# A change to a kernel

A Trainium2 kernel in raw Bass. Each change is traced through the code before it is run; then its result is given, and at the end why.

## The inputs

From the reference program:

~~~python
kernel_name = 'mk_seq_preln_d1_jaxref_r4_8f208d'
~~~

The reference program's inputs, by name, type and shape:

~~~text
L0_attn_x: float32 [2, 2048, 256]
L0_attn_W: float32 [256, 1024]
L0_attn_b: float32 [1024]
L0_attn_input_bias: float32 [256]
L0_attn_scale: float32 [256]
L0_ffn_ln_gamma: float32 [256]
L0_ffn_ln_beta: float32 [256]
L0_ffn_fc1_q: int32 [256, 1024]
L0_ffn_fc1_scales: float32 [2, 1024]
L0_ffn_fc1_bias: float32 [1024]
L0_ffn_fc2_q: int32 [1024, 256]
L0_ffn_fc2_scales: float32 [8, 256]
L0_ffn_fc2_bias: float32 [256]
~~~

## The kernel

This version passes the check below. Parts that the changes do not touch are left out, as marked.

~~~python
from contextlib import ExitStack
import concourse.bass as bass
from concourse import mybir
F32 = mybir.dt.float32
F32R = mybir.dt.float32r
I32 = mybir.dt.int32
ALU = mybir.AluOpType
ACT = mybir.ActivationFunctionType
P = 128
SEQS, STEPS, D = 2, 2048, 256
GATES, F = 4 * D, 1024
T = 512
TT = T // P
CHUNKS = SEQS * STEPS // T
KD = D // P
KF = F // P
GJ = GATES // P
CAP = 10.0
EPS_N, EPS_RMS, EPS_LN = 1e-6, 1e-8, 1e-5
ZERO_POINT = 128.0
GATE_ORDER = [0, 1, 2, 3, 6, 7, 4, 5]
Z_SOONER = [0, 1, 4, 5, 2, 3, 6, 7]
I_TILES, F_TILES, Z_TILES, O_TILES = (0, 1), (2, 3), (4, 5), (6, 7)
COL_B, COL_IB, COL_GAMMA, COL_BETA, COL_B1 = 0, GJ, GJ + KD, GJ + 2 * KD, GJ + 3 * KD
COLS = COL_B1 + KF
XBUFS = 5
YBUFS = 4
TINY = 2.0 ** -60
IDLE_PASSES = 16
def at(c, per, k):
    return per * c + k
def tile_of(c, j):
    return Z_SOONER[j] if c == 3 else j
def exists(c):
    return 0 <= c < CHUNKS
def layer(nc, x, w_gates, cols, scale_row, fc1_q, fc1_scale_cols, fc2_q, fc2_scales, b2_row, out):
    x_view = x.rearrange("s (c t p) d -> s c p t d", t=TT, p=P)
    out_view = out.rearrange("s (c t p) d -> s c p t d", t=TT, p=P)
    with ExitStack() as ctx:
        def sb(name, shape, dt=F32):
            return ctx.enter_context(nc.sbuf_tensor(name, shape, dt))
        def ps(name, shape):
            return ctx.enter_context(nc.psum_tensor(name, shape, F32))
        def sem(name):
            return ctx.enter_context(nc.semaphore(name))
        wg_hi = sb("wg_hi", [P, KD, GATES], F32R)
        wg_lo = sb("wg_lo", [P, KD, GATES], F32R)
# ... lines 48 to 51 left out
        wg_raw = sb("wg_raw", [P, KD, GATES])
# ... lines 53 to 69 left out
        rows = sb("rows", [P, XBUFS, TT, D])
        xn = sb("xn", [P, TT, D])
# ... lines 72 to 84 left out
        bn1 = sb("bn1", [P, TT, 6])
        mv1 = sb("mv1", [P, TT, 2])
        ve1 = sb("ve1", [P, 2, TT])
        nm1 = sb("nm1", [P, 2, TT])
        r1 = sb("r1", [P, 2, TT])
        nr1 = sb("nr1", [P, 2, TT])
# ... lines 91 to 100 left out
        minus_half = sb("minus_half", [P, TT])
# ... lines 102 to 104 left out
        def z_bank(u):
            return z_ps[:, u].rearrange("p n d -> p (n d)")
        def gate_bank(c, j):
            if c == 1 and j in Z_TILES:
                return z_bank(j - Z_TILES[0])
            if c == 3 and j < 4:
                return mm_ps[:, 2 + j % 2]
            return mm_ps[:, (j + 2) % 4 if c == 2 or (c == 1 and j in O_TILES) else j % 4]
        def fc1_bank(c, j):
            if c == 0 and j in (4, 5):
                return z_bank(j - 4)
            return mm_ps[:, j % 4 if c > 0 else j % 6]
        def fc2_out(c, n):
            if c == CHUNKS - 1 and n == TT - 1:
                return mm_ps[:, 0, 0:D]
            return z_ps[:, n // 2, n % 2]
        def xt(c):
            if c == 1:
                return [y_hi[:, 0:KD], y_lo[:, 0:KD]]
            return [y_more[:, 0:KD], y_more[:, KD:2 * KD]] if c == 3 else [xt_hi[:], xt_lo[:]]
        def y_high_of(c, j):
            if c != CHUNKS - 2:
                return y_hi[:, j]
            return (wg_hi if j < 4 else wg_lo)[:, j % 4 // 2, j % 2 * T:j % 2 * T + T]
        def y_low_of(c, j):
            if c != CHUNKS - 2:
                return y_lo[:, j]
            if j < 4:
                return (xt_hi if j < 2 else xt_lo)[:, j % 2]
            return y_more[:, j - 4]
        ident_ready, half_ready, zeros_ready = sem("ident_ready"), sem("half_ready"), sem("zeros_ready")
        wg_in = [sem(f"wg_in{k}") for k in range(KD)]
        q1_in, q2_in, s1_in, s2_in, col_in, row_in, b2_in = (sem(n) for n in (
            "q1_in", "q2_in", "s1_in", "s2_in", "col_in", "row_in", "b2_in"))
        bias_ready, b2_halved, carry_zeroed = sem("bias_ready"), sem("b2_halved"), sem("carry_zeroed")
        wg_split_hi, wg_split_lo = sem("wg_split_hi"), sem("wg_split_lo")
        w1_scaled, w1_rounded, w1_ready = sem("w1_scaled"), sem("w1_rounded"), sem("w1_ready")
        unit_step, ratio_step, share_ready = sem("unit_step"), sem("ratio_step"), sem("share_ready")
        ratio_spread, share_spread = sem("ratio_spread"), sem("share_spread")
        w2_scaled, w2_rounded, w2_ready = (sem(n) for n in ("w2_scaled", "w2_rounded", "w2_ready"))
        w1_negated = sem("w1_negated")
        beta_w1, b1_ready = sem("beta_w1"), sem("b1_ready")
        x_half_landed = sem("x_half_landed")
        x_landed = [sem(f"x_landed{b}") for b in range(XBUFS)]
        out_landed = [sem(f"out_landed{u}") for u in range(2)]
        ln1_stat, ln1_r, xn_done = sem("ln1_stat"), sem("ln1_r"), sem("xn_done")
        xt_ready, xt_hi_done, xt_lo_done = sem("xt_ready"), sem("xt_hi_done"), sem("xt_lo_done")
        pre_done, gate_done = sem("pre_done"), sem("gate_done")
        i_ready, iz_ready = sem("i_ready"), sem("iz_ready")
        max_done, den_done, num_done, carried = (sem(n) for n in ("max_done", "den_done", "num_done", "carried"))
        denom_ready, recip_done = sem("denom_ready"), sem("recip_done")
        oc_ready = sem("oc_ready")
        newton_done, h_done, ht_ready = sem("newton_done"), sem("h_done"), sem("ht_ready")
        sq_done, ms_ready, rrms_ready = sem("sq_done"), sem("ms_ready"), sem("rrms_ready")
        hs_done, x1_done = sem("hs_done"), sem("x1_done")
        ln2_stat, ln2_r, g_done = sem("ln2_stat"), sem("ln2_r"), sem("g_done")
        base_r, base_done = sem("base_r"), sem("base_done")
        biased = [sem(f"biased{u}") for u in range(2)]
        gt_ready, gt_hi_done, gt_lo_done = sem("gt_ready"), sem("gt_hi_done"), sem("gt_lo_done")
        fc1_done, silu_done = sem("fc1_done"), sem("silu_done")
        y_hi_done, y_lo_done = sem("y_hi_done"), sem("y_lo_done")
        fc2_done, final_done = sem("fc2_done"), sem("final_done")
        block = ctx.enter_context(nc.Block())
        @block.sync
        def _(sp):
            def load_x(c):
                if c >= XBUFS:
                    for u in range(2):
                        sp.wait_ge(out_landed[u], at(c - XBUFS, 16, 16))
                sp.dma_start(rows[:, c % XBUFS], x_view[c % SEQS, c // SEQS]).then_inc(x_landed[c % XBUFS], 16)
            sp.dma_start(rows[:, 0, 0:2], x_view[0, 0, :, 0:2]).then_inc(x_half_landed, 16)
            sp.dma_start(wg_raw[:, 0], w_gates[0:P, :]).then_inc(wg_in[0], 16)
            sp.dma_start(col[:], cols).then_inc(col_in, 16)
            load_x(1)
            load_x(2)
            sp.dma_start(q1[:], fc1_q.rearrange("(k p) f -> p k f", p=P)).then_inc(q1_in, 16)
            sp.dma_start(scale_bc[:], scale_row.partition_broadcast(P)).then_inc(row_in, 16)
            sp.dma_start(q2[:], fc2_q.rearrange("(k p) f -> p k f", p=P)).then_inc(q2_in, 16)
            sp.wait_ge(wg_split_lo, KD)
            sp.dma_start(s2, fc2_scales.partition_broadcast(P)).then_inc(s2_in, 16)
            sp.dma_start(b2_bc[:], b2_row.partition_broadcast(P)).then_inc(b2_in, 16)
            load_x(3)
            load_x(4)
            for c in range(CHUNKS):
                for u in range(2 if c < CHUNKS - 1 else 1):
                    sp.wait_ge(final_done, at(c, 2, u + 1))
                    sp.dma_start(out_view[c % SEQS, c // SEQS, :, 2 * u:2 * u + 2],
                                 rows[:, c % XBUFS, 2 * u:2 * u + 2]).then_inc(out_landed[u], 16)
                if exists(c + XBUFS):
                    load_x(c + XBUFS)
            c = CHUNKS - 1
            for n in range(2, TT):
                sp.wait_ge(final_done, at(c, 2, n))
                sp.dma_start(out_view[c % SEQS, c // SEQS, :, n], rows[:, c % XBUFS, n]).then_inc(out_landed[1], 16)
            sp.wait_ge(out_landed[0], 16 * CHUNKS)
            sp.wait_ge(out_landed[1], 16 * (CHUNKS + 1))
        @block.tensor
        def _(pe):
            def three_passes(dst, w_pair, w_at, a_pair, a_at, start, stop):
                (wh, wl), (ah, al) = w_pair, a_pair
                pe.matmul(dst, wh[w_at], ah[a_at], start=start, stop=False)
                pe.matmul(dst, wh[w_at], al[a_at], start=False, stop=False)
                return pe.matmul(dst, wl[w_at], ah[a_at], start=False, stop=stop)
            def gates(c, tiles):
                x_hi, x_lo = xt(c)
                for j in tiles:
                    if c == 1 and j in Z_TILES:
                        pe.wait_ge(w1_scaled, 1)
                    elif c == 1 and j in O_TILES:
                        pe.wait_ge(gate_done, at(1, 8, j - 5))
                    elif c == 3 and j < 2:
                        pe.wait_ge(gate_done, at(2, 8, j + 5))
                    elif c == 3 and j < 4:
                        pe.wait_ge(silu_done, at(0, 8, j + 1))
                    elif c == 3 and j < 6:
                        pe.wait_ge(silu_done, at(0, 8, j + 3))
                    elif j >= 4:
                        pe.wait_ge(gate_done, at(c, 8, j - 3))
                    elif c >= 3:
                        pe.wait_ge(silu_done, at(c - 3, 8, j + 5))
                    elif c == 2 and j < 2:
                        pe.wait_ge(gate_done, at(1, 8, j + 3))
                    elif c >= 1:
                        pe.wait_ge(gate_done, at(c - 1, 8, j + 5))
                    dst = gate_bank(c, j)
                    f = slice(GATE_ORDER[tile_of(c, j)] * P, GATE_ORDER[tile_of(c, j)] * P + P)
                    if j > 0:
                        for k in range(KD):
                            ins = three_passes(dst, (wg_hi, wg_lo), (slice(None), k, f), (x_hi, x_lo),
                                               (slice(None), k), k == 0, k == KD - 1)
                        ins.then_inc(pre_done, 1)
                        continue
                    for k in range(KD):
                        pe.wait_ge(xt_hi_done, at(c, 2, k + 1))
                        pe.matmul(dst, wg_hi[:, k, f], x_hi[:, k], start=(k == 0), stop=False)
                        pe.matmul(dst, wg_lo[:, k, f], x_hi[:, k], start=False, stop=False)
                    for k in range(KD):
                        pe.wait_ge(xt_lo_done, at(c, 2, k + 1))
                        ins = pe.matmul(dst, wg_hi[:, k, f], x_lo[:, k], start=False, stop=(k == KD - 1))
                    ins.then_inc(pre_done, 1)
            def first_two_gates():
                x_hi, x_lo = xt(0)
                f = [slice(GATE_ORDER[j] * P, GATE_ORDER[j] * P + P) for j in range(2)]
                for k in range(KD):
                    pe.wait_ge(xt_hi_done, k + 1)
                    pe.wait_ge(wg_split_hi, k + 1)
                    for j in range(2):
                        pe.matmul(gate_bank(0, j), wg_hi[:, k, f[j]], x_hi[:, k], start=(k == 0), stop=False)
                    pe.wait_ge(wg_split_lo, k + 1)
                    for j in range(2):
                        pe.matmul(gate_bank(0, j), wg_lo[:, k, f[j]], x_hi[:, k], start=False, stop=False)
# ... lines 256 to 293 left out
            def fc2_block(c, n, k):
                dst, rows_of = fc2_out(c, n), slice(n * P, n * P + P)
                hi, lo = y_high_of(c, k)[:, rows_of], y_low_of(c, k)[:, rows_of]
                pe.matmul(dst, hi, w2_hi[:, k], start=(k == 0), stop=False)
                pe.matmul(dst, hi, w2_lo[:, k], start=False, stop=False)
                return pe.matmul(dst, lo, w2_hi[:, k], start=False, stop=(k == KF - 1))
            def fc2(c, tiles, blocks=range(KF)):
                for n in tiles:
                    u = n // 2
                    if n % 2 == 0:
                        pe.wait_ge(final_done, at(c - 1, 2, u + 1))
                    for k in blocks:
                        if n == 0:
                            pe.wait_ge(y_lo_done, at(c, 8, k + 1))
                        ins = fc2_block(c, n, k)
                    if blocks[-1] == KF - 1 and (n % 2 or (c == CHUNKS - 1 and n == 2)):
                        ins.then_inc(fc2_done, 1)
# ... lines 311 to 323 left out
            def fc2_both(c):
                for k in range(KF):
                    for u in range(2):
                        if k == 0:
                            pe.wait_ge(final_done, at(c - 1, 2, u + 1))
                        if u == 0:
                            pe.wait_ge(y_lo_done, at(c, 8, k + 1))
                        fc2_block(c, 2 * u, k)
            def x_turned(c):
                pe.wait_ge(xn_done, at(c, 4, 4))
                for k in range(KD):
                    if c in (1, 2):
                        pe.wait_ge(xt_lo_done, at(c - 1, 2, k + 1))
                    elif c == 3:
                        pe.wait_ge(hs_done, at(0, 4, 2 * k + 2))
                    elif c > 3:
                        pe.wait_ge(gt_lo_done, at(c - 3, 2, k + 1))
                    for n in range(TT):
                        ins = pe.transpose(t_ps[:, k, n * P:(n + 1) * P], xn[:, n, k * P:(k + 1) * P], ident[:])
                    ins.then_inc(xt_ready, 1)
            def g_turned(c):
                pe.wait_ge(g_done, at(c, 4, 4))
                for k in range(KD):
                    if c == 0:
                        pe.wait_ge(xt_lo_done, at(3, 2, k + 1))
                    else:
                        pe.wait_ge(hs_done, at(c, 4, 2 * k + 2))
                    for n in range(TT):
                        ins = pe.transpose(t_ps[:, k, n * P:(n + 1) * P], g[:, n, k * P:(k + 1) * P], ident[:])
                    ins.then_inc(gt_ready, 1)
# ... lines 354 to 366 left out
            def shifted_bias(tiles):
                pe.wait_ge(w1_scaled, KD)
                for j in tiles:
                    for k in range(KD):
                        f = slice(j * P, (j + 1) * P)
                        ins = pe.matmul(z_ps[:, 1, 0, j:j + 1], w1_f[:, f] if k else w1_hi[:, 0, f].bitcast(F32),
                                        col[:, COL_BETA + k:COL_BETA + k + 1], start=(k == 0), stop=(k == KD - 1))
                if tiles[-1] == KF - 1:
                    ins.then_inc(beta_w1, 1)
            def idle_passes(count):
                for _ in range(count):
                    pe.matmul(mm_ps[:, 3], gt_hi[:, 0, 0:P], gt_hi[:, 0], start=True, stop=True)
            def spread(of):
                for j in range(KF):
                    ins = pe.transpose(z_bank(j // 4)[:, j % 4 * P:j % 4 * P + P], of[:, j:j + 1].to_broadcast([P, P]),
                                       ident[:])
                return ins
# ... lines 384 to 386 left out
            for n in range(TT):
                pe.wait_ge(xn_done, n + 1)
                for k in range(KD):
                    ins = pe.transpose(t_ps[:, k, n * P:(n + 1) * P], xn[:, n, k * P:(k + 1) * P], ident[:])
                    if n == TT - 1:
                        ins.then_inc(xt_ready, 1)
            first_two_gates()
            gates(0, range(2, 6))
# ... lines 395 to 461 left out
        def _(act):
            def capped(c):
                return xn[:].rearrange("p t d -> p (t d)").rearrange("p (k m) -> p k m", m=T) if c == 3 else rec[c % 2][:, 1]
            def gates(c, tiles):
                s = c % 2
                for j in tiles:
                    if c >= 2 and j == (2 if c == 3 else 0):
                        act.wait_ge(h_done, at(c - 2, 1, 1))
                    act.wait_ge(pre_done, at(c, 8, j + 1))
                    m = tile_of(c, j)
                    bias, tile = gate_bias[:, m:m + 1], gate_bank(c, j)
                    if m in I_TILES:
                        ins = act.activation(capped(c)[:, m], tile, ACT.Tanh, bias=bias, scale=1.0 / CAP)
                    elif m in F_TILES:
                        ins = act.activation(f_gate[:, s, m - 2], tile, ACT.Sigmoid, bias=bias, scale=-1.0)
                    elif m in Z_TILES:
                        ins = act.activation(rec[s][:, 2, m - 4], tile, ACT.Tanh, bias=bias)
                    else:
                        ins = act.activation(o_gate[:, s, m - 6], tile, ACT.Sigmoid, bias=bias)
                    ins.then_inc(gate_done, 1)
            def exp_i(c):
                act.wait_ge(gate_done, at(c, 8, 2))
                act.activation(rec[c % 2][:, 1], capped(c), ACT.Exp, scale=CAP).then_inc(i_ready, 1)
            def reciprocal(c):
                r = rec[c % 2][:, 1]
                act.wait_ge(denom_ready, at(c, 1, 1))
                act.activation(r, rec[c % 2][:, 0], ACT.Ln).then_inc(recip_done, 1)
                act.wait_ge(recip_done, at(c, 2, 1))
                act.activation(r, r, ACT.Exp, scale=-1.0).then_inc(recip_done, 1)
            def x_normalised(c, tiles=range(TT)):
                act.wait_ge(ln1_r, at(c, 2, 2))
                act.wait_ge(xt_ready, at(c - 1, 2, 2))
                if c == 4:
                    act.wait_ge(i_ready, at(3, 1, 1))
                for n in tiles:
                    act.activation(xn[:, n], rows[:, c % XBUFS, n], ACT.Identity, bias=nr1[:, c % 2, n:n + 1],
                                   scale=r1[:, c % 2, n:n + 1]).then_inc(xn_done, 1)
            def x_high(c):
                if c == 2:
                    act.wait_ge(pre_done, at(0, 8, 8))
                elif c == 4:
                    act.wait_ge(pre_done, at(2, 8, 8))
                elif c >= 5:
                    act.wait_ge(pre_done, at(c - 1, 8, 8))
                for k in range(KD):
                    act.wait_ge(xt_ready, at(c, 2, k + 1))
                    act.activation(xt(c)[0][:, k], t_ps[:, k], ACT.Copy).then_inc(xt_hi_done, 1)
            def g_high(c):
                for k in range(KD):
                    act.wait_ge(gt_ready, at(c, 2, k + 1))
                    act.activation(gt_hi[:, k], t_ps[:, k], ACT.Copy,
                                   scale=col[:, COL_GAMMA + k:COL_GAMMA + k + 1]).then_inc(gt_hi_done, 1)
            def square_sums(c):
                for n in range(TT):
                    if n % 2 == 0:
                        act.wait_ge(ht_ready, at(c, 2, n // 2 + 1))
                    act.activation(g[:, n], t_ps[:, n // 2, n % 2 * D:n % 2 * D + D], ACT.Square,
                                   accum_out=sumsq[:, c % 2, n:n + 1]).then_inc(sq_done, 1)
            def g_normalised(c):
                act.wait_ge(ln2_r, at(c, 2, 2))
                for n in range(TT):
                    act.activation(g[:, n], rows[:, c % XBUFS, n], ACT.Identity, bias=nr2[:, 1, n:n + 1],
                                   scale=r2[:, 1, n:n + 1]).then_inc(g_done, 1)
            def silu_alone(c, tiles):
                for j in tiles:
                    act.wait_ge(fc1_done, at(c, 8, j + 1))
                    if c >= 1 or j >= YBUFS:
                        act.wait_ge(y_lo_done, at(c, 8, j + 1 - YBUFS))
                    act.activation(y[:, j % YBUFS], fc1_bank(c, j), ACT.Silu, bias=b1_all[:, j:j + 1],
                                   scale=unit[:, j:j + 1]).then_inc(silu_done, 1)
            def silu(c, tiles):
                for j in tiles:
                    act.wait_ge(fc1_done, at(c, 8, j + 1))
                    if c >= 1 or j >= YBUFS:
                        act.wait_ge(y_lo_done, at(c, 8, j + 1 - YBUFS))
                    act.activation(y[:, j % YBUFS], fc1_bank(c, j), ACT.Silu, bias=b1_all[:, j:j + 1],
                                   scale=unit[:, j:j + 1]).then_inc(silu_done, 1)
                    act.wait_ge(silu_done, at(c, 8, j + 1))
                    act.activation(y_high_of(c, j), y[:, j % YBUFS], ACT.Copy).then_inc(y_hi_done, 1)
            act.dma_start(rows[:, 0, 2:TT], x_view[0, 0, :, 2:TT]).then_inc(x_landed[0], 16)
            act.dma_start(wg_raw[:, 1], w_gates[P:2 * P, :]).then_inc(wg_in[1], 16)
            act.preload_act_table_set("sigmoid_and_others")
            for k in range(KD):
                act.wait_ge(wg_in[k], 16)
                act.activation(wg_hi[:, k], wg_raw[:, k], ACT.Copy).then_inc(wg_split_hi, 1)
            x_high(0)
            act.wait_ge(bias_ready, 3)
            gates(0, I_TILES)
            act.preload_act_table_set("natural_log_exp_and_others")
            exp_i(0)
            act.preload_act_table_set("sigmoid_and_others")
            gates(0, F_TILES)
            gates(0, range(4, 6))
            x_high(1)
            gates(0, range(6, GJ))
            x_normalised(2)
            gates(1, I_TILES)
            act.preload_act_table_set("natural_log_exp_and_others")
# ... lines 560 to 566 left out
            act.wait_ge(w1_scaled, 1)
            act.activation(w1_hi[:, 1], w1_f, ACT.Copy).then_inc(w1_rounded, 1)
            x_normalised(3)
            gates(2, range(2, 5))
            x_high(3)
# ... lines 572 to 576 left out
            for u in range(2):
                half = slice(u * KF // 2, (u + 1) * KF // 2)
                act.activation(w2_hi[:, half], w2_f[:, half], ACT.Copy).then_inc(w2_rounded, 1)
            act.preload_act_table_set("natural_log_exp_and_others")
            exp_i(2)
# ... lines 582 to 585 left out
            for j in range(2):
                act.wait_ge(silu_done, at(0, 8, j + 1))
                act.activation(y_hi[:, j], y[:, j], ACT.Copy).then_inc(y_hi_done, 1)
            silu(0, range(2, 4))
            silu_alone(0, range(4, KF))
            square_sums(1)
            gates(3, range(2, 4))
            for j in range(4, KF):
                act.wait_ge(silu_done, at(0, 8, j + 1))
                act.activation(y_hi[:, j], y[:, j % YBUFS], ACT.Copy).then_inc(y_hi_done, 1)
            act.preload_act_table_set("sigmoid_and_others")
            gates(3, range(4, GJ))
# ... lines 598 to 644 left out
            reciprocal(7)
            act.preload_act_table_set("silu_and_others")
            silu(6, range(0, 2))
            square_sums(7)
            silu(6, range(2, KF))
            g_normalised(7)
            g_high(7)
            silu(7, range(KF))
        @block.vector
        def _(dve):
            def ln1_sums(c):
                b = c % XBUFS
                if c == 0:
                    dve.wait_ge(x_half_landed, 16)
                else:
                    dve.wait_ge(x_landed[b], at(c // XBUFS, 16, 16))
                for n in range(TT):
                    if c == 0 and n == 2:
                        dve.wait_ge(x_landed[0], 16)
                    dve.bn_stats(bn1[:, n], rows[:, b, n]).then_inc(ln1_stat, 1)
            def ln1_means(c):
                s = c % 2
                dve.wait_ge(ln1_stat, at(c, 10, TT))
                for n in range(TT):
                    dve.bn_aggr(mv1[:, n], bn1[:, n]).then_inc(ln1_stat, 1)
                dve.wait_ge(ln1_stat, at(c, 10, 2 * TT))
                if c >= 2:
                    dve.wait_ge(ln1_r, at(c - 2, 2, 2))
                dve.tensor_scalar(ve1[:, s], mv1[:, :, 1], EPS_LN, None, ALU.add).then_inc(ln1_stat, 1)
                dve.tensor_scalar(nm1[:, s], mv1[:, :, 0], -1.0, None, ALU.mult).then_inc(ln1_stat, 1)
            def ln1(c):
                ln1_sums(c)
                ln1_means(c)
            def x_normalised(c):
                dve.wait_ge(ln1_r, at(c, 2, 2))
                if c >= 1:
                    dve.wait_ge(xt_ready, at(c - 1, 2, 2))
                for n in range(TT):
                    dve.tensor_scalar(xn[:, n], rows[:, c % XBUFS, n], r1[:, c % 2, n:n + 1], nr1[:, c % 2, n:n + 1],
                                      ALU.mult, ALU.add).then_inc(xn_done, 1)
            def x_low(c):
                for k in range(KD):
                    dve.wait_ge(xt_hi_done, at(c, 2, k + 1))
                    dve.tensor_tensor(xt(c)[1][:, k], t_ps[:, k], xt(c)[0][:, k].bitcast(F32), ALU.subtract
                                      ).then_inc(xt_lo_done, 1)
            def g_low(c):
                for k in range(KD):
                    dve.wait_ge(gt_hi_done, at(c, 2, k + 1))
                    dve.scalar_tensor_tensor(out=gt_lo[:, k], in0=t_ps[:, k],
                                             scalar=col[:, COL_GAMMA + k:COL_GAMMA + k + 1],
                                             in1=gt_hi[:, k].bitcast(F32), op0=ALU.mult, op1=ALU.subtract
                                             ).then_inc(gt_lo_done, 1)
            def maximum(c, blocks):
                s = c % 2
                dve.wait_ge(i_ready, at(c, 1, 1))
                dve.wait_ge(gate_done, at(c, 8, 6 if c == 3 else 4))
                if c >= 2:
                    dve.wait_ge(ht_ready, at(c - 2, 2, 2))
                    dve.wait_ge(carried, at(c - 2, 2, 2))
                else:
                    dve.wait_ge(carry_zeroed, 2)
                for k in blocks:
                    dve.tensor_tensor_scan(rec[s][:, 0, k], f_gate[:, s, k], rec[s][:, 1, k], carry[:, s, 0, k:k + 1],
                                           ALU.mult, ALU.max).then_inc(max_done, 1)
            def denominators(c, blocks):
                s = c % 2
                dve.wait_ge(iz_ready, at(c, 1, 1))
                for k in blocks:
                    dve.tensor_tensor_scan(rec[s][:, 1, k], f_gate[:, s, k], rec[s][:, 1, k], carry[:, s, 1, k:k + 1],
                                           ALU.mult, ALU.add).then_inc(den_done, 1)
            def divisor(c):
                s = c % 2
                dve.wait_ge(max_done, at(c, 2, 2))
                dve.wait_ge(den_done, at(c, 2, 2))
                dve.tensor_copy(carry[:, s, 0:2], rec[s][:, 0:2, :, T - 1]).then_inc(carried, 1)
                dve.wait_ge(carried, at(c, 2, 1))
                dve.scalar_tensor_tensor(out=rec[s][:, 0], in0=rec[s][:, 0], scalar=EPS_N, in1=rec[s][:, 1],
                                         op0=ALU.mult, op1=ALU.add).then_inc(denom_ready, 1)
            def numerators(c, blocks=range(KD)):
                s = c % 2
                for k in blocks:
                    dve.tensor_tensor_scan(rec[s][:, 2, k], f_gate[:, s, k], rec[s][:, 2, k], carry[:, s, 2, k:k + 1],
                                           ALU.mult, ALU.add).then_inc(num_done, 1)
                if blocks[-1] < KD - 1:
                    return
                dve.wait_ge(num_done, at(c, 2, 2))
                dve.tensor_copy(carry[:, s, 2], rec[s][:, 2, :, T - 1]).then_inc(carried, 1)
            def input_times_z(c):
                r = rec[c % 2]
                dve.wait_ge(i_ready, at(c, 1, 1))
                dve.wait_ge(gate_done, at(c, 8, 6))
                dve.tensor_tensor(r[:, 2], r[:, 2], r[:, 1], ALU.mult).then_inc(iz_ready, 1)
            def o_times_c(c):
                oc = rec[c % 2][:, 2]
                dve.wait_ge(carried, at(c, 2, 2))
                dve.wait_ge(gate_done, at(c, 8, 8))
                dve.tensor_tensor(oc, oc, o_gate[:, c % 2], ALU.mult).then_inc(oc_ready, 1)
            def newton(c):
                d = rec[c % 2][:, 0]
                dve.wait_ge(recip_done, at(c, 2, 2))
                dve.tensor_tensor(d, d, rec[c % 2][:, 1], ALU.mult).then_inc(newton_done, 1)
            def refined(c):
                v = rec[c % 2][:, 1]
                dve.wait_ge(newton_done, at(c, 2, 1))
                dve.scalar_tensor_tensor(out=v, in0=rec[c % 2][:, 0], scalar=2.0, in1=v, op0=ALU.subtract,
                                         op1=ALU.mult, reverse0=True).then_inc(newton_done, 1)
            def h(c):
                dve.wait_ge(newton_done, at(c, 2, 2))
                dve.wait_ge(oc_ready, at(c, 1, 1))
                dve.tensor_tensor(rec[c % 2][:, 0], rec[c % 2][:, 1], rec[c % 2][:, 2], ALU.mult).then_inc(h_done, 1)
            def mean_square(c):
                dve.wait_ge(sq_done, at(c, 4, 4))
                dve.tensor_scalar(meansq[:, c % 2], sumsq[:, c % 2], 1.0 / D, EPS_RMS, ALU.mult, ALU.add
                                  ).then_inc(ms_ready, 1)
            def h_scaled(c):
                dve.wait_ge(rrms_ready, at(c, 1, 1))
                for n in range(TT):
                    dve.scalar_tensor_tensor(out=g[:, n], in0=t_ps[:, n // 2, n % 2 * D:n % 2 * D + D],
                                             scalar=rrms[:, c % 2, n:n + 1], in1=scale_bc[:],
                                             op0=ALU.mult, op1=ALU.mult).then_inc(hs_done, 1)
            def residual(c):
                b = c % XBUFS
                dve.wait_ge(hs_done, at(c, 4, 4))
                dve.wait_ge(xn_done, at(c, 4, 4))
                dve.tensor_tensor(rows[:, b], rows[:, b], g[:], ALU.add).then_inc(x1_done, 1)
            def ln2_sums(c):
                dve.wait_ge(x1_done, at(c, 1, 1))
                for n in range(TT):
                    dve.bn_stats(bn2[:, n], rows[:, c % XBUFS, n]).then_inc(ln2_stat, 1)
            def ln2(c):
                s = c % 2
                dve.wait_ge(ln2_stat, at(c, 11, TT))
                for n in range(TT):
                    dve.bn_aggr(mv2[:, n], bn2[:, n]).then_inc(ln2_stat, 1)
                dve.wait_ge(ln2_stat, at(c, 11, 2 * TT))
                if c >= 2:
                    dve.wait_ge(base_r, at(c - 2, 3, 3))
                dve.tensor_scalar(ve2[:, s, 1], mv2[:, :, 1], 1.0 + EPS_LN, EPS_LN * EPS_LN, ALU.mult, ALU.add
                                  ).then_inc(ln2_stat, 1)
                dve.tensor_scalar(nm2[:, s], mv2[:, :, 0], -1.0, None, ALU.mult).then_inc(ln2_stat, 1)
                dve.tensor_scalar(ve2[:, s, 0], mv2[:, :, 1], EPS_LN, None, ALU.add).then_inc(ln2_stat, 1)
            def y_low(c, tiles):
                for j in tiles:
                    dve.wait_ge(y_hi_done, at(c, 8, j + 1))
                    dve.tensor_tensor(y_low_of(c, j), y[:, j % YBUFS], y_high_of(c, j).bitcast(F32), ALU.subtract
                                      ).then_inc(y_lo_done, 1)
            def last_final(n):
                b = (CHUNKS - 1) % XBUFS
                dve.wait_ge(fc2_done, at(CHUNKS - 1, 2, n))
                dve.wait_ge(biased[(CHUNKS - 1) % 2], 16 * (CHUNKS // 2))
                dve.scalar_tensor_tensor(out=rows[:, b, n], in0=fc2_out(CHUNKS - 1, n), scalar=0.5, in1=rows[:, b, n],
                                         op0=ALU.mult, op1=ALU.add).then_inc(final_done, 1)
            def final(c, u):
                b = c % XBUFS
                dve.wait_ge(fc2_done, at(c, 2, u + 1))
                dve.wait_ge(biased[c % 2], at(c // 2, 16, 16))
                dve.scalar_tensor_tensor(out=rows[:, b, 2 * u:2 * u + 2], in0=z_ps[:, u], scalar=0.5,
                                         in1=rows[:, b, 2 * u:2 * u + 2], op0=ALU.mult, op1=ALU.add
                                         ).then_inc(final_done, 1)
            dve.memset(gt_hi[:, 0].bitcast(F32), 0.0).then_inc(zeros_ready, 1)
            dve.memset(minus_half[:], -0.5).then_inc(half_ready, 1)
            dve.memset(carry[:, :, 0], 1.0).then_inc(carry_zeroed, 1)
            dve.memset(carry[:, :, 1:3], 0.0).then_inc(carry_zeroed, 1)
            ln1(0)
            x_normalised(0)
            for k in range(KD):
                dve.wait_ge(wg_split_hi, k + 1)
                dve.tensor_tensor(wg_lo[:, k], wg_raw[:, k], wg_hi[:, k].bitcast(F32), ALU.subtract
                                  ).then_inc(wg_split_lo, 1)
            x_low(0)
            dve.wait_ge(col_in, 16)
            dve.scalar_tensor_tensor(out=gate_bias[:, 0:2], in0=col[:, 0:2], scalar=1.0,
                                     in1=col[:, COL_IB:COL_IB + KD], op0=ALU.mult, op1=ALU.add).then_inc(bias_ready, 1)
            dve.tensor_scalar(gate_bias[:, 2:4], col[:, 2:4], -1.0, None, ALU.mult)
            dve.tensor_copy(gate_bias[:, 4:6], col[:, 6:8])
            dve.tensor_copy(gate_bias[:, 6:8], col[:, 4:6]).then_inc(bias_ready, 1)
            dve.wait_ge(bias_ready, 2)
            dve.tensor_scalar(gate_bias[:, 0:2], gate_bias[:, 0:2], 1.0 / CAP, None, ALU.mult).then_inc(bias_ready, 1)
            ln1(1)
            ln1_sums(2)
            x_normalised(1)
            dve.wait_ge(s1_in, 16)
            dve.tensor_tensor(tiny[:], s1[:, 0], s1[:, 0], ALU.mult).then_inc(unit_step, 1)
            dve.wait_ge(unit_step, 1)
            dve.tensor_scalar(tiny[:], tiny[:], TINY * TINY, 2.0 * TINY, ALU.is_lt, ALU.mult).then_inc(unit_step, 1)
            dve.wait_ge(unit_step, 2)
            dve.tensor_tensor(unit[:], s1[:, 0], tiny[:], ALU.add).then_inc(unit_step, 1)
            dve.wait_ge(unit_step, 3)
            dve.reciprocal(per_unit[:], unit[:]).then_inc(ratio_step, 1)
# ... lines 834 to 836 left out
            dve.wait_ge(unit_step, 4)
            dve.tensor_scalar(share[:], share[:], -1.0, 1.0, ALU.mult, ALU.add).then_inc(share_ready, 1)
            ln1_means(2)
            maximum(0, range(KD))
# ... lines 841 to 843 left out
            dve.scalar_tensor_tensor(out=w1_f, in0=q1[:, 1], scalar=-ZERO_POINT,
                                     in1=z_ps[:].rearrange("p u n d -> p (u n d)"),
                                     op0=ALU.add, op1=ALU.mult).then_inc(w1_scaled, 1)
            denominators(0, range(KD))
            divisor(0)
# ... lines 849 to 857 left out
            dve.scalar_tensor_tensor(out=w1_hi[:, 0], in0=q1[:, 0], scalar=-ZERO_POINT,
                                     in1=z_ps[:].rearrange("p u n d -> p (u n d)"),
                                     op0=ALU.add, op1=ALU.mult).then_inc(w1_scaled, 1)
            dve.wait_ge(row_in, 16)
            h_scaled(0)
# ... lines 863 to 868 left out
            dve.scalar_tensor_tensor(out=w2_f, in0=q2[:], scalar=-ZERO_POINT, in1=s2,
                                     op0=ALU.add, op1=ALU.mult).then_inc(w2_scaled, 1)
            maximum(1, range(KD))
            g_low(0)
# ... lines 873 to 876 left out
            dve.wait_ge(b1_ready, 1)
            dve.tensor_tensor(b1_all[:], b1_all[:], col[:, COL_B1:COL_B1 + KF], ALU.add).then_inc(b1_ready, 1)
            numerators(1)
            o_times_c(1)
            newton(1)
            refined(1)
            h(1)
            y_low(0, range(0, 4))
            dve.wait_ge(w2_rounded, 2)
            dve.tensor_tensor(w2_lo[:], w2_f, w2_hi[:].bitcast(F32), ALU.subtract).then_inc(w2_ready, 1)
            mean_square(1)
            ln1_sums(4)
            h_scaled(1)
            y_low(0, range(4, KF))
            residual(1)
            ln2_sums(1)
# ... lines 893 to 895 left out
            denominators(2, range(KD))
            divisor(2)
            numerators(2, range(0, 1))
            g_low(1)
            numerators(2, range(1, KD))
            newton(2)
            o_times_c(2)
            refined(2)
            y_low(1, range(0, 1))
            h(2)
            y_low(1, range(1, 2))
            x_low(4)
            y_low(1, range(2, 4))
            mean_square(2)
            final(0, 0)
            h_scaled(2)
            y_low(1, range(4, 5))
            residual(2)
            y_low(1, range(5, 6))
            final(0, 1)
            ln2_sums(2)
            y_low(1, range(6, 7))
            ln2(2)
            y_low(1, range(7, KF))
            maximum(3, range(KD))
            for t in range(4, CHUNKS - 1):
                if t == 4:
                    ln1(t + 1)
                    denominators(t - 1, range(KD))
                    divisor(t - 1)
                    numerators(t - 1)
                    o_times_c(t - 1)
                    g_low(t - 2)
                    newton(t - 1)
                    refined(t - 1)
                    h(t - 1)
                    x_low(t + 1)
                    y_low(t - 2, range(0, 1))
                    input_times_z(t)
                    y_low(t - 2, range(1, 2))
                    final(t - 3, 0)
                else:
                    y_low(t - 3, range(6, KF))
                    ln1(t + 1)
                    if t == 5:
                        maximum(t - 1, range(KD))
# ... lines 942 to 997 left out
            h(7)
            y_low(6, range(0, 2))
            mean_square(7)
            h_scaled(7)
            final(5, 1)
            residual(7)
            y_low(6, range(2, 5))
            ln2_sums(7)
            ln2(7)
            y_low(6, range(5, KF))
            g_low(7)
            final(6, 0)
            y_low(7, range(KF))
            final(6, 1)
            final(7, 0)
            last_final(2)
            last_final(3)
        @block.gpsimd
        def _(pool):
            def negated(lo, hi, done):
                pool.tensor_scalar(lo, hi.bitcast(F32), -1.0, 0.0, ALU.mult, ALU.add).then_inc(done, 1)
            def whole_added(lo, whole, done, ready):
                pool.wait_ge(done, 1)
                pool.dma_start(lo, whole, accum_op=ALU.add).then_inc(ready, 16)
            def ln1_root(c):
                s = c % 2
                pool.wait_ge(ln1_stat, at(c, 10, 10))
                if c >= 2:
                    pool.wait_ge(xn_done, at(c - 2, 4, 4))
                pool.tensor_tensor(r1[:, s], ve1[:, s], minus_half[:], ALU.pow).then_inc(ln1_r, 1)
                pool.wait_ge(ln1_r, at(c, 2, 1))
                pool.tensor_tensor(nr1[:, s], nm1[:, s], r1[:, s], ALU.mult).then_inc(ln1_r, 1)
            def input_times_z(c):
                r = rec[c % 2]
                pool.wait_ge(i_ready, at(c, 1, 1))
                pool.wait_ge(gate_done, at(c, 8, 6))
                pool.tensor_tensor(r[:, 2], r[:, 2], r[:, 1], ALU.mult).then_inc(iz_ready, 1)
            def rms_root(c):
                pool.wait_ge(ms_ready, at(c, 1, 1))
                pool.tensor_tensor(rrms[:, c % 2], meansq[:, c % 2], minus_half[:], ALU.pow).then_inc(rrms_ready, 1)
            def ln2_root(c):
                s = c % 2
                pool.wait_ge(ln2_stat, at(c, 11, 11))
                if c >= 1:
                    pool.wait_ge(g_done, at(c - 1, 4, 4))
                pool.tensor_tensor(r2[:, 1], ve2[:, s, 1], minus_half[:], ALU.pow).then_inc(ln2_r, 1)
                pool.wait_ge(ln2_r, at(c, 2, 1))
                pool.tensor_tensor(nr2[:, 1], nm2[:, s], r2[:, 1], ALU.mult).then_inc(ln2_r, 1)
            def g_normalised(c):
                pool.wait_ge(ln2_r, at(c, 2, 2))
                for n in range(TT):
                    pool.tensor_scalar(g[:, n], rows[:, c % XBUFS, n], r2[:, 1, n:n + 1], nr2[:, 1, n:n + 1],
                                       ALU.mult, ALU.add).then_inc(g_done, 1)
            def base(c):
                s, b = c % 2, c % XBUFS
                pool.wait_ge(ln2_stat, at(c, 11, 11))
                if c >= 1:
                    pool.wait_ge(base_done, at(c - 1, 4, 4))
                pool.tensor_tensor(r2[:, 0], ve2[:, s, 0], minus_half[:], ALU.pow).then_inc(base_r, 1)
                pool.wait_ge(base_r, at(c, 3, 1))
                pool.tensor_tensor(nr2[:, 0], nm2[:, s], r2[:, 0], ALU.mult).then_inc(base_r, 1)
                pool.tensor_scalar(up2[:], r2[:, 0], 1.0, None, ALU.add).then_inc(base_r, 1)
                pool.wait_ge(base_r, at(c, 3, 3))
                pool.wait_ge(g_done, at(c, 4, 4))
                for n in range(TT):
                    pool.tensor_scalar(rows[:, b, n], rows[:, b, n], up2[:, n:n + 1], nr2[:, 0, n:n + 1],
                                       ALU.mult, ALU.add).then_inc(base_done, 1)
                pool.wait_ge(base_done, at(c, 4, 4))
                pool.wait_ge(b2_halved, 1)
                pool.dma_start(rows[:, b], b2_bc[:].unsqueeze(1).to_broadcast([P, TT, D]), accum_op=ALU.add
                               ).then_inc(biased[c % 2], 16)
            pool.dma_start(s1[:], fc1_scale_cols).then_inc(s1_in, 16)
            pool.memset(ident[:], 0.0).then_inc(ident_ready, 1)
            pool.wait_ge(ident_ready, 1)
            pool.affine_select(out=ident[:], in_=ident[:], compare_op=ALU.not_equal, fill=1.0, base=0,
                               pattern=[[-1, P]], channel_multiplier=1).then_inc(ident_ready, 1)
            pool.wait_ge(half_ready, 1)
            ln1_root(0)
            ln1_root(1)
            ln1_root(2)
            input_times_z(0)
            pool.wait_ge(b2_in, 16)
            pool.tensor_scalar(b2_bc[:], b2_bc[:], 0.5, 0.0, ALU.mult, ALU.add).then_inc(b2_halved, 1)
            ln1_root(3)
            rms_root(0)
            pool.wait_ge(w1_rounded, 1)
            negated(w1_lo[:], w1_hi[:, 1], w1_negated)
            whole_added(w1_lo[:], w1_f, w1_negated, w1_ready)
            pool.wait_ge(x1_done, at(0, 1, 1))
            input_times_z(1)
# ... lines 1088 to 1090 left out
            ln2_root(1)
            ln1_root(4)
            base(0)
            pool.wait_ge(h_done, at(2, 1, 1))
# ... lines 1095 to 1098 left out
            for t in range(4, CHUNKS - 1):
                ln1_root(t + 1)
                base(t - 3)
                rms_root(t - 1)
# ... lines 1103 to 1112 left out
def kernel(L0_attn_x, L0_attn_W, L0_attn_b, L0_attn_input_bias, L0_attn_scale, L0_ffn_ln_gamma, L0_ffn_ln_beta,
# ... lines 1114 to 1117 left out
    def by_partition(v):
        return np.asarray(v).reshape(-1, P).T
# ... lines 1120 to 1133 left out
    args = [nc.dram_tensor(n, a.shape, mybir.dt.from_np(a.dtype), kind="ExternalInput").ap() for n, a in arrays.items()]
    out = nc.dram_tensor("out", (SEQS, STEPS, D), F32, kind="ExternalOutput").ap()
# ... lines 1136 to 1139 left out
~~~

## The check

Each version is built for the chip and then run in the instruction-level simulator with its race detector on. The run must end, and the outputs must be finite and agree with the reference within bounds. A version can fail by a data race, a semaphore race, a deadlock, NaN or inf, wrong values, a read of memory that it has not written, or a refusal by the build. The simulator fills memory that was never written with NaN and refuses most reads of bytes that still belong to an earlier tile.

## Change 1, to the kernel above

~~~diff
--- before.py
+++ after.py
@@ -147,6 +147,7 @@
         x_half_landed = sem("x_half_landed")
         x_landed = [sem(f"x_landed{b}") for b in range(XBUFS)]
         out_landed = [sem(f"out_landed{u}") for u in range(2)]
+        first_stat, first_r = sem("first_stat"), sem("first_r")
         ln1_stat, ln1_r, xn_done = sem("ln1_stat"), sem("ln1_r"), sem("xn_done")
         xt_ready, xt_hi_done, xt_lo_done = sem("xt_ready"), sem("xt_hi_done"), sem("xt_lo_done")
         pre_done, gate_done = sem("pre_done"), sem("gate_done")
@@ -173,14 +174,15 @@
                         sp.wait_ge(out_landed[u], at(c - XBUFS, 16, 16))
                 sp.dma_start(rows[:, c % XBUFS], x_view[c % SEQS, c // SEQS]).then_inc(x_landed[c % XBUFS], 16)
             sp.dma_start(rows[:, 0, 0:2], x_view[0, 0, :, 0:2]).then_inc(x_half_landed, 16)
-            sp.dma_start(wg_raw[:, 0], w_gates[0:P, :]).then_inc(wg_in[0], 16)
+            for u in range(2):
+                sp.dma_start(wg_raw[:, 0, u * T:(u + 1) * T], w_gates[0:P, u * T:(u + 1) * T]).then_inc(wg_in[0], 16)
             sp.dma_start(col[:], cols).then_inc(col_in, 16)
             load_x(1)
             load_x(2)
             sp.dma_start(q1[:], fc1_q.rearrange("(k p) f -> p k f", p=P)).then_inc(q1_in, 16)
             sp.dma_start(scale_bc[:], scale_row.partition_broadcast(P)).then_inc(row_in, 16)
             sp.dma_start(q2[:], fc2_q.rearrange("(k p) f -> p k f", p=P)).then_inc(q2_in, 16)
-            sp.wait_ge(wg_split_lo, KD)
+            sp.wait_ge(wg_split_lo, 2 * KD)
             sp.dma_start(s2, fc2_scales.partition_broadcast(P)).then_inc(s2_in, 16)
             sp.dma_start(b2_bc[:], b2_row.partition_broadcast(P)).then_inc(b2_in, 16)
             load_x(3)
@@ -208,6 +210,8 @@
             def gates(c, tiles):
                 x_hi, x_lo = xt(c)
                 for j in tiles:
+                    if c == 0 and j == 4:
+                        pe.wait_ge(wg_split_lo, 2 * KD)
                     if c == 1 and j in Z_TILES:
                         pe.wait_ge(w1_scaled, 1)
                     elif c == 1 and j in O_TILES:
@@ -539,11 +543,15 @@
                     act.wait_ge(silu_done, at(c, 8, j + 1))
                     act.activation(y_high_of(c, j), y[:, j % YBUFS], ACT.Copy).then_inc(y_hi_done, 1)
             act.dma_start(rows[:, 0, 2:TT], x_view[0, 0, :, 2:TT]).then_inc(x_landed[0], 16)
-            act.dma_start(wg_raw[:, 1], w_gates[P:2 * P, :]).then_inc(wg_in[1], 16)
+            for u in range(2):
+                act.dma_start(wg_raw[:, 1, u * T:(u + 1) * T], w_gates[P:2 * P, u * T:(u + 1) * T]
+                              ).then_inc(wg_in[1], 16)
             act.preload_act_table_set("sigmoid_and_others")
-            for k in range(KD):
-                act.wait_ge(wg_in[k], 16)
-                act.activation(wg_hi[:, k], wg_raw[:, k], ACT.Copy).then_inc(wg_split_hi, 1)
+            for u in range(2):
+                for k in range(KD):
+                    act.wait_ge(wg_in[k], 16 * (u + 1))
+                    act.activation(wg_hi[:, k, u * T:(u + 1) * T], wg_raw[:, k, u * T:(u + 1) * T], ACT.Copy
+                                   ).then_inc(wg_split_hi, 1)
             x_high(0)
             act.wait_ge(bias_ready, 3)
             gates(0, I_TILES)
@@ -654,13 +662,8 @@
         def _(dve):
             def ln1_sums(c):
                 b = c % XBUFS
-                if c == 0:
-                    dve.wait_ge(x_half_landed, 16)
-                else:
-                    dve.wait_ge(x_landed[b], at(c // XBUFS, 16, 16))
+                dve.wait_ge(x_landed[b], at(c // XBUFS, 16, 16))
                 for n in range(TT):
-                    if c == 0 and n == 2:
-                        dve.wait_ge(x_landed[0], 16)
                     dve.bn_stats(bn1[:, n], rows[:, b, n]).then_inc(ln1_stat, 1)
             def ln1_means(c):
                 s = c % 2
@@ -672,13 +675,44 @@
                     dve.wait_ge(ln1_r, at(c - 2, 2, 2))
                 dve.tensor_scalar(ve1[:, s], mv1[:, :, 1], EPS_LN, None, ALU.add).then_inc(ln1_stat, 1)
                 dve.tensor_scalar(nm1[:, s], mv1[:, :, 0], -1.0, None, ALU.mult).then_inc(ln1_stat, 1)
+            def first_ln1():
+                dve.wait_ge(x_half_landed, 16)
+                for n in range(2):
+                    dve.bn_stats(bn1[:, n], rows[:, 0, n]).then_inc(first_stat, 1)
+                dve.wait_ge(first_stat, 2)
+                for n in range(2):
+                    dve.bn_aggr(mv1[:, n], bn1[:, n]).then_inc(first_stat, 1)
+                dve.wait_ge(first_stat, 4)
+                dve.tensor_scalar(ve1[:, 0, 0:2], mv1[:, 0:2, 1], EPS_LN, None, ALU.add).then_inc(first_stat, 1)
+                dve.tensor_scalar(nm1[:, 0, 0:2], mv1[:, 0:2, 0], -1.0, None, ALU.mult).then_inc(first_stat, 1)
+                dve.wait_ge(x_landed[0], 16)
+                for n in range(2, TT):
+                    dve.bn_stats(bn1[:, n], rows[:, 0, n]).then_inc(ln1_stat, 2)
+                dve.wait_ge(ln1_stat, 4)
+                for n in range(2, TT):
+                    dve.bn_aggr(mv1[:, n], bn1[:, n]).then_inc(ln1_stat, 2)
+                dve.wait_ge(ln1_stat, 8)
+                dve.tensor_scalar(ve1[:, 0, 2:TT], mv1[:, 2:TT, 1], EPS_LN, None, ALU.add).then_inc(ln1_stat, 1)
+                dve.tensor_scalar(nm1[:, 0, 2:TT], mv1[:, 2:TT, 0], -1.0, None, ALU.mult).then_inc(ln1_stat, 1)
+            def first_x_normalised(u):
+                if u == 0:
+                    dve.wait_ge(first_r, 2)
+                else:
+                    dve.wait_ge(ln1_r, 2)
+                for n in range(2 * u, 2 * u + 2):
+                    dve.tensor_scalar(xn[:, n], rows[:, 0, n], r1[:, 0, n:n + 1], nr1[:, 0, n:n + 1],
+                                      ALU.mult, ALU.add).then_inc(xn_done, 1)
+            def wg_low(u, k):
+                half = slice(u * T, (u + 1) * T)
+                dve.wait_ge(wg_split_hi, u * KD + k + 1)
+                dve.tensor_tensor(wg_lo[:, k, half], wg_raw[:, k, half], wg_hi[:, k, half].bitcast(F32), ALU.subtract
+                                  ).then_inc(wg_split_lo, 1)
             def ln1(c):
                 ln1_sums(c)
                 ln1_means(c)
             def x_normalised(c):
                 dve.wait_ge(ln1_r, at(c, 2, 2))
-                if c >= 1:
-                    dve.wait_ge(xt_ready, at(c - 1, 2, 2))
+                dve.wait_ge(xt_ready, at(c - 1, 2, 2))
                 for n in range(TT):
                     dve.tensor_scalar(xn[:, n], rows[:, c % XBUFS, n], r1[:, c % 2, n:n + 1], nr1[:, c % 2, n:n + 1],
                                       ALU.mult, ALU.add).then_inc(xn_done, 1)
@@ -805,13 +839,14 @@
             dve.memset(minus_half[:], -0.5).then_inc(half_ready, 1)
             dve.memset(carry[:, :, 0], 1.0).then_inc(carry_zeroed, 1)
             dve.memset(carry[:, :, 1:3], 0.0).then_inc(carry_zeroed, 1)
-            ln1(0)
-            x_normalised(0)
+            first_ln1()
+            first_x_normalised(0)
+            wg_low(0, 0)
+            first_x_normalised(1)
+            wg_low(0, 1)
+            x_low(0)
             for k in range(KD):
-                dve.wait_ge(wg_split_hi, k + 1)
-                dve.tensor_tensor(wg_lo[:, k], wg_raw[:, k], wg_hi[:, k].bitcast(F32), ALU.subtract
-                                  ).then_inc(wg_split_lo, 1)
-            x_low(0)
+                wg_low(1, k)
             dve.wait_ge(col_in, 16)
             dve.scalar_tensor_tensor(out=gate_bias[:, 0:2], in0=col[:, 0:2], scalar=1.0,
                                      in1=col[:, COL_IB:COL_IB + KD], op0=ALU.mult, op1=ALU.add).then_inc(bias_ready, 1)
@@ -1019,6 +1054,15 @@
             def whole_added(lo, whole, done, ready):
                 pool.wait_ge(done, 1)
                 pool.dma_start(lo, whole, accum_op=ALU.add).then_inc(ready, 16)
+            def first_ln1_root():
+                halves = slice(0, 2), slice(2, TT)
+                for u, stat, count, r in ((0, first_stat, 6, first_r), (1, ln1_stat, 10, ln1_r)):
+                    pool.wait_ge(stat, count)
+                    pool.tensor_tensor(r1[:, 0, halves[u]], ve1[:, 0, halves[u]], minus_half[:, halves[u]], ALU.pow
+                                       ).then_inc(r, 1)
+                    pool.wait_ge(r, 1)
+                    pool.tensor_tensor(nr1[:, 0, halves[u]], nm1[:, 0, halves[u]], r1[:, 0, halves[u]], ALU.mult
+                                       ).then_inc(r, 1)
             def ln1_root(c):
                 s = c % 2
                 pool.wait_ge(ln1_stat, at(c, 10, 10))
@@ -1072,7 +1116,7 @@
             pool.affine_select(out=ident[:], in_=ident[:], compare_op=ALU.not_equal, fill=1.0, base=0,
                                pattern=[[-1, P]], channel_multiplier=1).then_inc(ident_ready, 1)
             pool.wait_ge(half_ready, 1)
-            ln1_root(0)
+            first_ln1_root()
             ln1_root(1)
             ln1_root(2)
             input_times_z(0)
~~~

### Trace

1. Hunks in order.
   - Semaphores `first_stat` and `first_r` are added.
   - SP loads `wg_raw[:, 0]` as two 512-column DMAs, each adding 16 to `wg_in[0]`. Its wait before the `s2` load becomes `wg_split_lo >= 4`.
   - PE `gates` gains `wg_split_lo >= 4` at c=0, j=4.
   - ACT loads `wg_raw[:, 1]` as two DMAs on `wg_in[1]`, and the `wg_hi` copies become (u,k) halves waiting for 16 and then 32.
   - DVE `ln1_sums` loses its c=0 cases. `first_ln1`, `first_x_normalised` and `wg_low` are added, and `x_normalised` loses its c>=1 guard.
   - The DVE opening is reordered: `x_low(0)` moves ahead of the second-half lows.
   - Pool gains `first_ln1_root` in place of `ln1_root(0)`.

2. `first_stat` count. Two `bn_stats` give 2 and the wait is 2. Two `bn_aggr` give 4 and the wait is 4. `ve1` and `nm1` give 6, and Pool waits 6. The count and the data agree: columns 0:2 of `ve1` and `nm1` are written before Pool reads them.

3. `ln1_stat` count for chunk 0. Two `bn_stats` at 2 each give 4 (wait 4). Two `bn_aggr` at 2 each give 8 (wait 8). Two `tensor_scalar` give 10. Pool waits 10, and `at(1,10,4)` = 14 still means chunk 1's four sums. The increment of 2 departs from the usual compute increment of 1; the Trainium skill's overview lists compute semaphores as stepping by 1. Could a wait see a half step? Values run 2, 4, 6, 8, 9, 10, and each awaited value is reached only when all the needed instructions have ended. The arithmetic holds, which leaves only a small doubt about the build.

4. Is `bn1` or `mv1` reused too early? Chunk 1's `bn_stats` overwrites `bn1[:, 0:2]` after `first_stat >= 4` was waited on, and `bn1[:, 2:4]` after `ln1_stat >= 8`. `mv1` is rewritten after `ln1_stat >= 14`, whose sum includes both second-half `tensor_scalar` instructions. The first-half readers of `mv1` end in `first_stat` 5 and 6; Pool waits for 6, and DVE then waits `first_r >= 2` in `first_x_normalised(0)`. Ordered.

5. `first_ln1_root`. At u=0 it waits `first_stat >= 6`, takes the pow into `r1[:, 0, 0:2]` with `first_r` 1, waits 1, then multiplies with `first_r` 2. At u=1 it does the same on `ln1_r`, with 1 and 2. DVE reads columns 0 and 1 after `first_r >= 2`, and columns 2 and 3 after `ln1_r >= 2`. `minus_half` is covered by `half_ready`. The next write of `ve1[:, 0]` is chunk 2, after `ln1_r >= 2`, and the next write of `r1[:, 0]` waits `xn_done >= 4`. Both halves are closed by those waits.

6. Row data. Tiles 0 and 1 follow `x_half_landed >= 16`, and tiles 2 and 3 follow `x_landed[0] >= 16`, a single ACT DMA. Chunk 5 uses 32 on `x_landed[0]`, and that load is issued only after the output waits. `x_normalised(1)` waits `xt_ready >= 2`, unchanged.

7. Gate weights on PE. The ACT order is (u0,k0), (u0,k1), (u1,k0), (u1,k1), giving `wg_split_hi` 1 to 4. DVE produces `wg_split_lo` in the same order. `first_two_gates` is partly left out; its printed waits `k + 1` cover columns 0:256 of half 0. Tiles 2 and 3 use columns 256:512, still half 0, with both lows counted. Tile 4 maps to `GATE_ORDER[4]` = 6, columns 768:896, and waits `wg_split_lo >= 4`. That implies all highs too, since `wg_low` waits on them. Tiles 5 to 7 follow in PE order.

8. Could this deadlock? ACT needs only DMAs for its four copies, then does `x_high(0)`, which needs `xt_ready`. That needs the four xn tiles, which come from `first_x_normalised(0)` and `(1)`. The `wg_low(0,0)` between them needs `wg_split_hi` 1, which ACT gives without DVE. `x_low(0)` needs `xt_hi_done`, which depends on neither of the later lows. PE at tile 4 waits for 4, which DVE reaches after `x_low(0)`. There is no cycle.

9. `wg_raw` reuse by `s2`: SP waits `wg_split_lo >= 4`, so all eight half reads (four ACT, four DVE) are done. This is consistent with the raised constant.

10. DMA completion on `wg_in`. SP issues:
    `for u in range(2): sp.dma_start(wg_raw[:, 0, u * T:(u + 1) * T], ...).then_inc(wg_in[0], 16)`
    with nothing between the two trips. ACT does the same on `wg_in[1]`. The first consumer is `act.wait_ge(wg_in[k], 16 * (u + 1))`, that is 16 at u=0. Does 16 mean the first half landed? Each DMA covers 128 partitions, so it posts 16 separate +1s from 16 engines. The Trainium skill's page on DMA bandwidth and descriptors says that with two DMAs in flight on one semaphore, the wait for the earlier one can be met by the later one's early engine completions. It also says completion on an issuing queue is not FIFO. For example, engines 0 to 14 finish both transfers while engine 15 has finished neither: the sum is 30, the wait for 16 passes, and the partitions written by engine 15 have not landed.

11. Does another line order them? Before (u0,k0) ACT waits only for `wg_in[0] >= 16`. No wait stands between the two SP issues, or between the two ACT issues. The wait for 32 at u=1 is sound, since it takes everything, but it comes after the u=0 copies of `wg_raw[:, k, 0:512]`. So the u=0 wait can be met by different increments, for both values of k. The ambiguity remains open.

12. Comparison with the rest of the printed code. Output DMAs share `out_landed[u]`, but for chunks 0 to 2 the next `load_x` waits for that value before the next output is issued, and the later ones are awaited only by the full total. The two first-row halves have separate semaphores. Before the change each `wg_in[k]` carried one DMA. The new intermediate wait is therefore a new kind of dependence.

13. Operands. The sliced `ve1`, `nm1`, `r1` and `minus_half` have matching [P,2] shapes, and the `wg_low` half slices are [P,512] with the same bitcast as before. They fit the same engines as the originals.

14. Weighing. Arithmetic, layout, gate halves and progress all close. The remaining fault is the wait for 16 on `wg_in[0]` and `wg_in[1]` while two 16-increment DMAs are in flight. It is met at the first ACT copy and its form is a semaphore race; the unlanded-bytes read is its consequence. The forecast is that the race detector reports the semaphore. The residual chance of passing is that the detector treats DMAs of one queue as completing in order.

Verdict before the run: it fails with a semaphore race (chance of passing: 17 in 100).

### Result

The version failed with a semaphore race.

~~~text
SemaphoreRace: Activation (I-2192) waits for semaphore $103 wg_in0 >= 16, which can be met by SP (I-53) (incremented it to 16) and also by SP (I-54) (incremented it to 32): on hardware the wait may pass after either.
~~~

## Trying a fix

Steps 10 and 11 found it: ACT waits for `wg_in0` >= 16 at u=0, and the message names both SP loads, I-53 (to 16) and I-54 (to 32). `wg_in[1]` has the same form in ACT's loads. Each half of each `k` needs its own semaphore.

~~~diff
--- before.py
+++ after.py
@@ -134,5 +134,5 @@
             return y_more[:, j - 4]
         ident_ready, half_ready, zeros_ready = sem("ident_ready"), sem("half_ready"), sem("zeros_ready")
-        wg_in = [sem(f"wg_in{k}") for k in range(KD)]
+        wg_in = [sem(f"wg_in{i}") for i in range(2 * KD)]
         q1_in, q2_in, s1_in, s2_in, col_in, row_in, b2_in = (sem(n) for n in (
             "q1_in", "q2_in", "s1_in", "s2_in", "col_in", "row_in", "b2_in"))
@@ -176,5 +176,6 @@
             sp.dma_start(rows[:, 0, 0:2], x_view[0, 0, :, 0:2]).then_inc(x_half_landed, 16)
             for u in range(2):
-                sp.dma_start(wg_raw[:, 0, u * T:(u + 1) * T], w_gates[0:P, u * T:(u + 1) * T]).then_inc(wg_in[0], 16)
+                sp.dma_start(wg_raw[:, 0, u * T:(u + 1) * T], w_gates[0:P, u * T:(u + 1) * T]
+                             ).then_inc(wg_in[u * KD], 16)
             sp.dma_start(col[:], cols).then_inc(col_in, 16)
             load_x(1)
@@ -546,9 +547,9 @@
             for u in range(2):
                 act.dma_start(wg_raw[:, 1, u * T:(u + 1) * T], w_gates[P:2 * P, u * T:(u + 1) * T]
-                              ).then_inc(wg_in[1], 16)
+                              ).then_inc(wg_in[u * KD + 1], 16)
             act.preload_act_table_set("sigmoid_and_others")
             for u in range(2):
                 for k in range(KD):
-                    act.wait_ge(wg_in[k], 16 * (u + 1))
+                    act.wait_ge(wg_in[u * KD + k], 16)
                     act.activation(wg_hi[:, k, u * T:(u + 1) * T], wg_raw[:, k, u * T:(u + 1) * T], ACT.Copy
                                    ).then_inc(wg_split_hi, 1)
~~~

Each of the four half loads now adds 16 to its own entry, `wg_in[u * KD + k]`, and each ACT copy waits for the full 16 of exactly that load. Indices 0 to 3 match on both sides. The risks are two more semaphores and a left-out user of `wg_in` or of the split counts. The printed first-half counts on `first_stat`, `first_r`, `ln1_stat` and `ln1_r` close, so a pass is likely. Chance of passing: 88 in 100.

The patched version passed the check.

The pass confirms that one semaphore per half load closes the reported race; the pair on `wg_in[1]` was mended with it, and no run tested that hunk alone. The patched version was not run on a chip. The patch cures the fault: each wait for 16 now counts one transfer. It adds no wait and keeps the split loads and half copies, at the price of two more semaphores.

## Why change 1 failed

A wait for at least a count shows which transfer landed only if an increment that it did not count is ordered after the wait, or after the increments that it counted. Two DMAs issued in a row on one semaphore are ordered in neither way. The rule for engine completions is the one that step 10 takes from the Trainium skill's DMA page. Before the change each `wg_in[k]` carried a single DMA, so its 16 had one source.

On a chip the engines finish independently, so the copy into `wg_hi` could read bytes of `wg_raw` that have not landed; this kernel was not run there.

The trace in hindsight. The forecast before the run was right. Steps 10 and 11 decided it, and they hold. The patched version keeps `.then_inc(ln1_stat, 2)` and passes, so step 3's doubt about the build is settled for this check. Step 14's doubt, that DMAs of one queue might count as ordered, is settled by a message that names two SP DMAs. Step 9 rests on left-out lines for where `s2` lies, and step 7 partly on the cut `first_two_gates`; the pass brought no fault there to light. The report names only `wg_in0`; the same fault on `wg_in[1]` comes from the code.

To carry over. When several DMAs add to one semaphore, as when one load is split, check every wait for less than the full total: if a later DMA is ordered neither after that wait nor after the landing of the DMAs that it counts, the partial count does not show which of them landed.
